# A change to a kernel

A Trainium2 kernel in raw Bass. Each change is traced through the code before it is run; then its result is given, and at the end why.

## The inputs

From the reference program:

~~~python
kernel_name = 'mk_gnn_ffn_d2_gnn_r32_b489b9'
~~~

The reference program's inputs, by name, type and shape:

~~~text
x: float32 [3125, 256]
src: int32 [50000]
dst: int32 [50000]
L0_gnn_W_lin: float32 [256, 256]
L0_gnn_b_lin: float32 [256]
L0_gnn_W_gat: float32 [256, 256]
L0_gnn_attn_l: float32 [8, 32]
L0_gnn_attn_r: float32 [8, 32]
L0_gnn_gat_bias: float32 [256]
L0_ffn_W_fx: float32 [256, 512]
L0_ffn_b_fx: float32 [512]
L0_ffn_W_x: float32 [256, 512]
L0_ffn_b_x: float32 [512]
L0_ffn_W_slice: float32 [64, 64]
L0_ffn_b_slice: float32 [64]
L0_ffn_W_q: float32 [64, 64]
L0_ffn_W_k: float32 [64, 64]
L0_ffn_W_v: float32 [64, 64]
L0_ffn_W_out: float32 [512, 256]
L0_ffn_b_out: float32 [256]
L0_ffn_temperature: float32 [1, 8, 1, 1]
L1_gnn_W1: float32 [256, 512]
L1_gnn_b1: float32 [256]
L1_gnn_W2: float32 [256, 256]
L1_gnn_b2: float32 [256]
L1_gnn_w_ih: float32 [768, 256]
L1_gnn_w_hh: float32 [768, 256]
L1_gnn_b_ih: float32 [768]
L1_gnn_b_hh: float32 [768]
L1_gnn_gamma: float32 [256]
L1_gnn_beta: float32 [256]
L1_ffn_Wg: float32 [256, 8]
L1_ffn_bg: float32 [8]
L1_ffn_bias: float32 [8]
L1_ffn_W1: float32 [8, 256, 512]
L1_ffn_b1: float32 [8, 512]
L1_ffn_W2: float32 [8, 512, 256]
L1_ffn_b2: float32 [8, 256]
~~~

## The kernel

This version passes the check below. Parts that the changes do not touch are left out, as marked.

~~~python
from contextlib import ExitStack
import concourse.bass as bass
from concourse import mybir
from concourse.alu_op_type import AluOpType as ALU
ACT = mybir.ActivationFunctionType
F32 = mybir.dt.float32
I32 = mybir.dt.int32
AX = mybir.AxisListType.X
DVE, SP = mybir.EngineType.DVE, mybir.EngineType.SP
PE, ACTE = mybir.EngineType.PE, mybir.EngineType.Activation
P = 128
N = 3125
NT = -(-N // P)
NP = NT * P
TAIL = N - (NT - 1) * P
D = 256
# ... lines 17 to 26 left out
SH, SD = 8, 64
SI = SH * SD
PAIRS = SH // 2
NE, ED = 8, 512
EK = ED // P
U = 5
GROUPS = NT // U
BIG = 1.0e30
EPS = 1e-5
RW = 2 + 2 * H1
# ... lines 37 to 56 left out
    def sb(name, shape, dtype=F32):
        return ctx.enter_context(nc.sbuf_tensor(tag + name, shape, dtype))
    def sem(name):
        handle = nc.alloc_semaphore(name=tag + name)
        k.semaphores.append(handle)
        return handle
# ... lines 63 to 99 left out
def load_weights(k, sp, sem, pairs):
    for dst, src in pairs:
        sp.dma_start(dst, src).then_inc(sem, 16)
    return 16 * len(pairs)
# ... lines 104 to 107 left out
        self.placed, self.scattering, self.sent = sem("send_placed"), sem("scattering"), [sem("sent0"), sem("sent1")]
# ... lines 109 to 139 left out
def staggered(engine, stages):
    deepest = max(lag for _, lag in stages)
    first = deepest + 4 + (NT - deepest) % 4
# ... lines 143 to 153 left out
def row(v):
    return v.rearrange("(a d) -> a d", a=1)
def across(v):
    return row(v).to_broadcast([P, v.shape[0]])
def chunks(w):
    return w.rearrange("(c p) n -> p c n", p=P)
def setup(k):
    nc, t = k.nc, k.t
    ctx, sb, sem = phase(k)
    with ctx:
# ... lines 164 to 171 left out
        with nc.Block() as block:
# ... lines 173 to 188 left out
            def _(pool):
# ... lines 190 to 206 left out
                nc.gpsimd.affine_select(out=k.ident[:], in_=k.ident[:], compare_op=ALU.not_equal, fill=1.0,
                                        base=0, pattern=[[-1, P]], channel_multiplier=1).then_inc(made2, 1)
                nc.gpsimd.affine_select(out=k.tri_incl[:], in_=k.tri_incl[:], compare_op=ALU.is_ge, fill=0.0,
                                        base=0, pattern=[[1, P]], channel_multiplier=-1).then_inc(made2, 1)
                nc.gpsimd.affine_select(out=k.tri_strict[:], in_=k.tri_strict[:], compare_op=ALU.is_ge, fill=0.0,
                                        base=-1, pattern=[[1, P]], channel_multiplier=-1).then_inc(made2, 1)
                nc.gpsimd.affine_select(out=k.mask[:, NT - 1:NT], in_=k.mask[:, NT - 1:NT], compare_op=ALU.is_ge,
                                        fill=0.0, base=TAIL - 1, pattern=[[0, 1]],
                                        channel_multiplier=-1).then_inc(made2, 1)
# ... lines 216 to 236 left out
def sort_pass(k, shift, buckets):
    nc, t = k.nc, k.t
    ctx, sb, sem = phase(k)
    with ctx:
        bkt_i, bkt = sb("bucket_i", [P, EC], I32), sb("bucket", [P, EC])
        scan, part, pos = sb("scan", [P, EC]), sb("part", [P, EC]), sb("pos", [P, EC])
        counts, total, before = sb("counts", [P, P]), sb("total", [P, P]), sb("before", [P, P])
        sender = Sender(k, sb, sem)
        dve_step, source_set, counted, summed, placed, tallied, scanned, scattered, reloaded = (
# ... lines 246 to 309 left out
def edge_tables(k, sb, sem):
# ... lines 311 to 324 left out
        sem(s) for s in ("counted", "summed", "tiles_ready", "cum_ready", "grid_ready", "table_ready"))
    def number(pool):
# ... lines 327 to 329 left out
        step = Steps(dve, dve_step)
# ... lines 331 to 333 left out
        for n, (key, base, start, tile) in enumerate(((k.dst_i, k.base_dst, k.start_dst, k.tile_dst),
                                                      (k.src_i, k.base_src, k.start_src, k.tile_src))):
# ... lines 336 to 395 left out
def gat_tables(k):
    nc, t = k.nc, k.t
    ctx, sb, sem = phase(k)
    C = 2 * D + 2 * H1
    with ctx:
# ... lines 401 to 418 left out
        with nc.Block() as block:
# ... lines 420 to 442 left out
            def _(dve):
# ... lines 444 to 463 left out
                def leave(i, o):
                    bank, xsl = 2 + 2 * (o % 2), k.xs[:, bass.ts(i, D)]
# ... lines 466 to 538 left out
def gat_scores(k):
    nc, t = k.nc, k.t
    ctx, sb, sem = phase(k)
    W = 14
    with ctx:
        number, count, total = edge_tables(k, sb, sem)
# ... lines 545 to 554 left out
        landed = [sem("landed0"), sem("landed1")]
# ... lines 556 to 558 left out
        with nc.Block() as block:
# ... lines 560 to 586 left out
            def _(dve):
# ... lines 588 to 610 left out
                tail, head, first, final = (turned[:, n, :] for n in range(4))
                linked, reach, back, run, cin, cout = (line[:, n, :] for n in range(6))
# ... lines 613 to 648 left out
SLOTS = BATCH * BSETS
# ... lines 650 to 656 left out
def gat_edges(k):
    nc, t = k.nc, k.t
    ctx, sb, sem = phase(k)
    W = D + H1
    with ctx:
        acc = sb("acc", [P, NT * W])
        rec, rows = sb("rec", [P, SLOTS, RW], I32), sb("rows", [P, SLOTS, D])
# ... lines 664 to 673 left out
        placed, hot_made, hot_turned, hot_copied, expanded, scored, shifted, raised, weighted, exp_done, multiplied, added = (
            sem(s) for s in ("placed", "hot_made", "hot_turned", "hot_copied", "expanded", "scored", "shifted", "raised",
                             "weighted", "exp_done", "multiplied", "added"))
        with nc.Block() as block:
# ... lines 678 to 703 left out
            def _(dve):
# ... lines 705 to 797 left out
                base = step.n
                for i in range(NT):
                    a, xsl, y = acc3[:, i, 0:D], k.xs[:, bass.ts(i, D)], top[:, i % 2, :]
# ... lines 801 to 887 left out
def slice_attention(k):
    nc, t = k.nc, k.t
    ctx, sb, sem = phase(k)
    PD = 2 * SD
    with ctx:
# ... lines 893 to 908 left out
        token, norm = sb("token", [PD, PAIRS, PD]), sb("norm", [PD, PAIRS])
# ... lines 910 to 913 left out
        S = {n: sem(n) for n in (
            "loaded", "zeroed", "dve_step", "act_step", "stats_ready", "sqrt_ready", "fused", "copied", "bias_out",
            "bias_in", "w_ready", "normed", "turned", "turned_copied", "product", "scored", "raised", "weighed",
            "tokens", "soft_turned", "soft_kept", "fixed", "mid_pe", "mid_dve", "mid_act", "cut", "result",
            "added", "peaked", "summed")}
        HALVES = ((0, SD), (SD, PD))
        with nc.Block() as block:
# ... lines 921 to 943 left out
            def _(dve):
# ... lines 945 to 950 left out
                nc.vector.tensor_tensor(sl_row[:], k.ps[0:SH, 2, 0:SD], b_slice[:], ALU.add).then_inc(S["copied"], 1)
# ... lines 952 to 958 left out
                nc.vector.memset(token[:], 0.0).then_inc(S["fixed"], 1)
# ... lines 960 to 965 left out
                def norm_row(i, o):
                    if not isinstance(i, int) or i >= 4:
                        dve.wait_ge(S["turned"], i - 3)
                    nc.vector.tensor_scalar(xn[:, o, :], k.xs[:, bass.ts(i, D)], mv[:, 0, bass.ds(i, 1)],
                                            mv[:, 4, bass.ds(i, 1)], ALU.subtract, ALU.mult).then_inc(S["normed"], 1)
                def raise_scores(i, o):
# ... lines 972 to 982 left out
                    nc.vector.tensor_tensor(s3, s3, peak[:, o, :].unsqueeze(2).to_broadcast([P, SH, SD]),
                                            ALU.subtract).then_inc(S["raised"], 1)
                def divide(i, o):
                    s3 = soft[:, o, :].rearrange("p (h g) -> p h g", g=SD)
                    dve.wait_ge(S["weighed"], i + 1)
# ... lines 988 to 1037 left out
                with dve.Fori(0, GROUPS) as g:
                    for u in range(U):
                        i = g * U + u
                        dve.wait_ge(S["result"], i + 1)
                        xsl = k.xs[:, bass.ts(i, D)]
                        nc.vector.tensor_tensor(xsl, xsl, k.ps[:, u % 2, 0:D], ALU.add).then_inc(S["cut"], 1)
                        dve.wait_ge(S["cut"], NT + i + 1)
                        nc.vector.tensor_tensor(xsl, xsl, b_out[:], ALU.add).then_inc(S["added"], 1)
            @block.scalar
            def _(act):
                emit_sqrt(k, act, mv, S["stats_ready"], S["sqrt_ready"])
                def copy_turned(i, o):
# ... lines 1050 to 1052 left out
                    nc.scalar.copy(xt[:, o, :], k.ps[:, 0, 0:D]).then_inc(S["turned_copied"], 1)
                def exponents(i, o):
                    act.wait_ge(S["raised"], i + 1)
                    nc.scalar.activation(soft[:, o, :], soft[:, o, :], ACT.Exp).then_inc(S["weighed"], 1)
# ... lines 1057 to 1066 left out
                with act.Fori(0, GROUPS) as g:
                    for u in range(U):
                        i = g * U + u
                        act.wait_ge(S["result"], g * U)
# ... lines 1071 to 1073 left out
            def _(pe):
# ... lines 1075 to 1080 left out
                nc.tensor.matmul(k.ps[0:SH, 2, 0:SD], b_x[:], w_slice[:], start=True, stop=True).then_inc(S["fused"], 1)
# ... lines 1082 to 1146 left out
                with pe.Fori(0, GROUPS) as g:
                    for u in range(U):
                        i = g * U + u
                        pe.wait_ge(S["act_step"], i + 1)
                        pe.wait_ge(S["added"], i - 1 if u >= 2 else g * U)
# ... lines 1152 to 1155 left out
def message_tables(k):
    nc, t = k.nc, k.t
    ctx, sb, sem = phase(k)
    with ctx:
        w, b1 = sb("w", [P, KC, 2 * D]), sb("b1", [P, D])
# ... lines 1161 to 1167 left out
        with nc.Block() as block:
# ... lines 1169 to 1182 left out
            def _(dve):
# ... lines 1184 to 1186 left out
                def norm_row(i, o):
                    if not isinstance(i, int) or i >= 4:
                        dve.wait_ge(turned, i - 3)
                    nc.vector.tensor_scalar(xn[:, o, :], k.xs[:, bass.ts(i, D)], mv[:, 0, bass.ds(i, 1)],
                                            mv[:, 4, bass.ds(i, 1)], ALU.subtract, ALU.mult).then_inc(normed, 1)
# ... lines 1192 to 1199 left out
            def _(act):
                emit_sqrt(k, act, mv, stats_ready, sqrt_ready)
                def keep_turned(i, o):
# ... lines 1203 to 1205 left out
                    nc.scalar.copy(xt[:, o, :], k.ps[:, o % 2, 0:D]).then_inc(turned_copied, 1)
# ... lines 1207 to 1226 left out
def message_edges(k):
    nc, t = k.nc, k.t
    ctx, sb, sem = phase(k)
    W = D + 1
    with ctx:
        acc = k.sums
        rec, rows = sb("rec", [P, SLOTS, 2], I32), sb("rows", [P, SLOTS, D])
# ... lines 1234 to 1239 left out
        placed, hot_made, hot_turned, hot_copied, expanded, raised, silu_done, multiplied, added, prepared = (
            sem(s) for s in ("placed", "hot_made", "hot_turned", "hot_copied", "expanded", "raised", "silu_done", "multiplied",
                             "added", "prepared"))
        with nc.Block() as block:
            @block.sync
            def _(sp):
                with sp.Fori(0, BODIES) as g:
                    for part in range(SLOTS // 8):
                        _, start = nc.values_load_multi_w_load_instructions(
                            k.start_src[0:1, bass.ds(g * SLOTS + part * 8, 8)], engines=(SP,), min_val=0, max_val=EP)
                        for n in range(8):
                            s = part * 8 + n
                            sp.wait_ge(raised, g * BSETS + s // BATCH + 1)
                            sp.dma_start(rec[:, s, :], t["rec_src"][bass.ds(start[n], P), :]).then_inc(rec_landed[s], 16)
            @block.gpsimd
            def _(pool):
                with pool.Fori(0, BODIES) as g:
                    for s in range(SLOTS):
                        pool.wait_ge(rec_landed[s], 16 * (g + 1))
                        pool.sem_inc(started, 1)
                        nc.gpsimd.indirect_dma_start(
                            rows[:, s, :], None, t["msg_rows"][:, :],
                            bass.IndirectOffsetOnAxis(ap=rec[:, s, 0:1], axis=0)).then_inc(row_landed[s], 16)
            @block.vector
            def _(dve):
                dve.sem_inc(raised, BSETS)
# ... lines 1266 to 1268 left out
                def find_places(g, c):
# ... lines 1270 to 1272 left out
                    nc.vector.tensor_tensor(places[:, c % 2, :], rec[:, s0:s0 + BATCH, 1].bitcast(F32),
                                            k.base_src[:, bass.ds(B * BATCH, BATCH)], ALU.subtract).then_inc(placed, 1)
# ... lines 1275 to 1282 left out
                def add_rows(g, c):
# ... lines 1284 to 1294 left out
                    last.then_inc(raised, 1)
# ... lines 1296 to 1332 left out
            def _(act):
# ... lines 1334 to 1340 left out
                def body(g, first, last):
                    if first:
                        copy_turned(0, 0)
                    for c in range(BSETS):
# ... lines 1345 to 1348 left out
                        act.wait_ge(raised, g * BSETS + c + 1 + BSETS)
# ... lines 1350 to 1353 left out
            def _(pe):
# ... lines 1355 to 1363 left out
                def expand(g, c, tile):
                    B = g * BSETS + c
                    pe.wait_ge(hot_copied, B + 1)
                    pe.wait_ge(raised, B + BSETS)
# ... lines 1368 to 1398 left out
def gated_update(k):
    nc, t = k.nc, k.t
    ctx, sb, sem = phase(k)
    W, G = D + 1, 3 * D
    FR = mybir.dt.float32r
    with ctx:
        w_hh, w_ih = sb("w_hh", [P, KC, G]), sb("w_ih", [P, KC, G])
        w2, b2 = sb("w2", [P, KC, D]), sb("b2", [P, KC])
# ... lines 1407 to 1411 left out
        inv, full = sb("inv", [P, NT]), sb("full", [P, NT])
# ... lines 1413 to 1422 left out
        S = {n: sem(n) for n in names}
        sums3 = k.sums[:].rearrange("p (i c) -> p i c", c=W)
        outv = k.new_rows
        with nc.Block() as block:
# ... lines 1427 to 1435 left out
            def _(pool):
# ... lines 1437 to 1441 left out
                nc.gpsimd.tensor_tensor(w_hh_l[:], w_hh[:], w_hh_h[:].bitcast(F32), ALU.subtract).then_inc(S["w_split"], 1)
                def add_beta(i, o):
                    pool.wait_ge(S["normed"], i + 1)
                    pool.sem_inc(S["adding"], 1)
                    xsl = k.xs[:, bass.ts(i, D)]
                    nc.gpsimd.tensor_tensor(xsl, xsl, beta[:], ALU.add)
                staggered(pool, [(add_beta, 0)])
                with pool.Fori(0, GROUPS) as g:
                    pool.wait_ge(S["layer_normed"], g + 1)
                    pool.sem_inc(S["adding"], 1)
# ... lines 1452 to 1456 left out
            def _(dve):
# ... lines 1458 to 1466 left out
                for n in range(2 * KC):
                    cols = slice(0, 2 * D) if n % 2 == 0 else slice(2 * D, G)
                    dve.wait_ge(S["w_high"], n + 1)
                    nc.vector.tensor_tensor(w_in_l[:, n // 2, cols], k.ps[:, n, 0:cols.stop - cols.start],
                                            w_in_h[:, n // 2, cols].bitcast(F32), ALU.subtract).then_inc(S["w_ready"], 1)
                dve.wait_ge(S["w_high"], 2 * KC + 1)
                nc.vector.tensor_tensor(bias_l[:], bias[:], bias_h[:].bitcast(F32), ALU.subtract).then_inc(S["w_ready"], 1)
# ... lines 1474 to 1483 left out
                def low_part(i, slot):
                    o = slot % 2
                    dve.wait_ge(S["turned_copied"], i + 1)
                    nc.vector.tensor_tensor(both_l[:, o, :, :], k.ps[:, o, :].rearrange("p (a b) -> p a b", b=P),
                                            both_h[:, o, :, :].bitcast(F32), ALU.subtract).then_inc(S["halved"], 1)
                def update(i, slot):
# ... lines 1490 to 1504 left out
                    nc.vector.tensor_scalar(outv[:, bass.ts(i, D)], new[:, o, :], 1.0, None,
                                            ALU.mult).then_inc(S["finished"], 1)
                staggered(dve, [(prepare, 0), (low_part, 1), (update, 2)])
                dve.wait_ge(S["finished"], NT)
# ... lines 1509 to 1516 left out
                with dve.Fori(0, GROUPS) as g:
                    dve.wait_ge(S["times_gamma"], g + 1)
                    for u in range(U):
                        xsl = k.xs[:, bass.ts(g * U + u, D)]
                        last = nc.vector.tensor_tensor(xsl, xsl, outv[:, bass.ts(g * U + u, D)], ALU.add)
                    last.then_inc(S["residual_added"], 1)
                dve.wait_ge(S["residual_added"], GROUPS)
            @block.scalar
            def _(act):
                emit_sqrt(k, act, mv, S["stats_ready"], S["sqrt_ready"])
                act.wait_ge(S["fused"], 1)
                for n in range(2 * KC):
                    cols = slice(0, 2 * D) if n % 2 == 0 else slice(2 * D, G)
                    nc.scalar.copy(w_in_h[:, n // 2, cols], k.ps[:, n, 0:cols.stop - cols.start]).then_inc(S["w_high"], 1)
                act.wait_ge(S["bias_whole"], 2)
                nc.scalar.copy(bias_h[:], bias[:]).then_inc(S["w_high"], 1)
                def copy_turned(i, slot):
# ... lines 1534 to 1538 left out
                    nc.scalar.copy(ones_t[:, o, :], k.ps[0:3, 6, 0:P]).then_inc(S["turned_copied"], 1)
                def gates(i, slot):
                    o = slot % 2
                    act.wait_ge(S["product"], i + 1)
                    if not isinstance(i, int) or i >= 2:
                        act.wait_ge(S["finished"], i - 1)
# ... lines 1545 to 1550 left out
            def _(pe):
# ... lines 1552 to 1577 left out
                def products(i, slot):
# ... lines 1579 to 1583 left out
                    def product(out, parts, cols, bias_cols):
                        first = True
                        for at, w_h, w_l in parts:
                            for c in range(KC):
                                x_h, x_l = both_h[:, o, at + c, :], both_l[:, o, at + c, :]
                                for x, w in ((x_h, w_h), (x_h, w_l), (x_l, w_h)):
                                    nc.tensor.matmul(out, x, w[:, c, cols], start=first, stop=False)
                                    first = False
# ... lines 1592 to 1598 left out
GS = 2 * P
EG = 2 * N // GS + NE
EG = EG + (-EG) % 4
SLOT_TILES = 2 * EG
assert EG % 4 == 0 and 2 * SLOT_TILES <= 512 and SLOT_TILES <= P
def grouped(engine, one):
    for n in range(4):
        one(n, n, 0)
    with engine.Fori(1, EG // 4 - 1) as q:
        for n in range(4):
            one(q * 4 + n, n, q)
    for n in range(EG - 4, EG):
        one(n, n % 4, EG // 4 - 1)
def experts(k):
    nc, t = k.nc, k.t
# ... lines 1614 to 1627 stand in the diff
        best = sb("best", [P, 6, NT])
        ends = sb("ends", [P, 6, NE])
        ends_i = sb("ends_i", [P, NE], I32)
        who = sb("who", [1, EG + 4], I32)
        spot_i, part_i = sb("spot_i", [P, 2 * NT], I32), sb("part_i", [P, 2, 2 * NT], I32)
        spot_f = sb("spot_f", [P, 2, 2 * NT])
        value = sb("value", [P, 2, 2 * NT])
# ... lines 1635 to 1641 stand in the diff
        y = sb("y", [P, 2, 2, D])
        spare = rows[:].rearrange("p s u d -> p (s u d)")
        HOTS, HIGHS = 2 * B5 * P, B5 * SLOT_TILES
        low_hot = spare[:, 0:HOTS].rearrange("p (b n c) -> p b n c", b=2, n=B5)
        high_hot = spare[:, HOTS:HOTS + HIGHS].rearrange("p (n c) -> p n c", n=B5)
# ... lines 1647 to 1662 stand in the diff
        with nc.Block() as block:
# ... lines 1664 to 1740 stand in the diff
                emit_norm(k, dve, st, mv, S["stats_ready"], S["sqrt_ready"], step)
                step(nc.vector.tensor_scalar(rank[:], k.iota[:, 0:NE], -1.0, float(NE), ALU.mult, ALU.add))
                def norm_row(i, o):
                    if not isinstance(i, int) or i >= 4:
                        dve.wait_ge(S["turned"], i - 3)
                        dve.wait_ge(stored[o], (i - o) * 4)
# ... lines 1747 to 1754 stand in the diff
                def same(v):
                    return v[:].unsqueeze(1).to_broadcast([P, NT, NE])
                step(nc.vector.tensor_tensor(logit[:], k.ps[:, 7, 0:NT * NE].rearrange("p (i e) -> p i e", e=NE),
                                             same(b_gate), ALU.add))
                step(nc.vector.tensor_tensor(logit[:], logit[:], same(g_bias), ALU.add))
                for hot, top in ((one, best[:, 0, :]), (two, best[:, 1, :])):
                    step(nc.vector.tensor_reduce(top, logit[:], AX, ALU.max))
                    step(nc.vector.tensor_tensor(eq[:], logit[:], spread(top), ALU.is_equal))
                    step(nc.vector.tensor_tensor(eq[:], eq[:], same(rank), ALU.mult))
# ... lines 1764 to 1768 left out
                nc.vector.tensor_tensor(best[:, 3, :], best[:, 1, :], best[:, 0, :], ALU.subtract).then_inc(S["gap"], 1)
                step(nc.vector.tensor_tensor(eq[:], one[:], two[:], ALU.add))
                nc.vector.tensor_tensor(eq[:], eq[:], spread(k.mask[:]), ALU.mult).then_inc(S["chosen"], 1)
                dve.wait_ge(S["gap_exp"], 1)
                step(nc.vector.tensor_scalar(best[:, 4, :], best[:, 3, :], 1.0, None, ALU.add))
                step(nc.vector.reciprocal(best[:, 4, :], best[:, 4, :]))
# ... lines 1775 to 1781 stand in the diff
                count, upto, groups, group_end, shift = (ends[:, n, :] for n in range(5))
                step(nc.vector.tensor_copy(cum, total))
                step(nc.vector.tensor_reduce(count, cum, AX, ALU.add))
                step(nc.vector.tensor_tensor_scan(cum.rearrange("p e i -> p (e i)"), k.ones_e[:, 0:NT * NE],
                                                  cum.rearrange("p e i -> p (e i)"), 0.0, ALU.mult, ALU.add))
                step(nc.vector.tensor_copy(upto, cum[:, :, NT - 1]))
                step(nc.vector.tensor_tensor(cum, cum, total, ALU.subtract))
                step(nc.vector.tensor_scalar(groups, count, float(GS - 1), None, ALU.add))
# ... lines 1790 to 1802 left out
                nc.vector.tensor_copy(who[:, 0:EG], slot_f[0:1, 0, 0:EG]).then_inc(S["experts_known"], 1)
# ... lines 1804 to 1814 left out
                for b in range(2 * NT // B5):
                    cols = slice(b * B5, (b + 1) * B5)
# ... lines 1817 to 1820 left out
                    step(nc.vector.tensor_tensor(high_hot, iota_h[:].unsqueeze(1).to_broadcast([P, B5, SLOT_TILES]),
                                                 spot_f[:, 1, cols].unsqueeze(2).to_broadcast([P, B5, SLOT_TILES]),
                                                 ALU.is_equal))
                    for v in range(2):
                        last = nc.vector.tensor_tensor(
                            moving[b % 2][:, :, v, :], high_hot,
                            value[:, v, cols].unsqueeze(2).to_broadcast([P, B5, SLOT_TILES]), ALU.mult)
                    last.then_inc(S["list_made"], 1)
                    dve.wait_ge(S["list_made"], b + 1)
                dve.wait_ge(S["listed"], 1)
# ... lines 1831 to 1844 stand in the diff
                                            x_h[:, s % 2].bitcast(F32), ALU.subtract).then_inc(S["x_low"], 1)
                def low_weights(g, s):
                    e = expert_of(DVE, g)
                    dve.wait_ge(S["w1_high"], g + 1)
                    nc.vector.tensor_tensor(
                        now_l[:, s % 2].rearrange("p c n -> p (c n)"),
                        w1[:].rearrange("p e c n -> p (e c n)")[:, bass.ds(e * (KC * ED), KC * ED)],
                        now_h[:, s % 2].rearrange("p c n -> p (c n)").bitcast(F32), ALU.subtract).then_inc(S["w1_low"], 1)
                def low_hidden(g, s):
# ... lines 1854 to 1865 stand in the diff
                        dve.wait_ge(S["based"], 2 * g + (u + 1))
                        nc.vector.tensor_scalar(y[:, s % 2, u, :], y[:, s % 2, u, :], slot_w[:, bass.ds(g * 2 + u, 1)],
                                                None, ALU.mult).then_inc(S["weighed"], 1)
                def one_group(g, s, q):
                    if not isinstance(g, int) or g < EG - 1:
                        low_rows(g + 1, s + 1)
# ... lines 1872 to 1882 stand in the diff
                def keep_turned(i, o):
                    act.wait_ge(S["turned"], i + 1)
                    if not isinstance(i, int) or i >= 4:
# ... lines 1886 to 1897 stand in the diff
                        act.wait_ge(S["hidden"], EK * (g - 1))
                    nc.scalar.copy(x_h[:, s % 2], k.ps[:, s % 2, :].rearrange("p (c n) -> p c n", n=GS)).then_inc(
                        S["x_high"], 1)
                def high_weights(g, s):
                    e = expert_of(ACTE, g)
                    if not isinstance(g, int) or g >= 2:
                        act.wait_ge(S["hidden"], EK * (g - 1))
                    nc.scalar.copy(now_h[:, s % 2].rearrange("p c n -> p (c n)"),
                                   w1[:].rearrange("p e c n -> p (e c n)")[:, bass.ds(e * (KC * ED), KC * ED)]).then_inc(
                                       S["w1_high"], 1)
                def raise_hidden(g, s):
                    e = expert_of(ACTE, g)
                    for m in range(EK):
                        act.wait_ge(S["hidden"], EK * g + (m + 1))
                        if m == 0 and (not isinstance(g, int) or g >= 1):
                            act.wait_ge(S["hidden_low"], g)
                        nc.scalar.activation(active[:, m, :], k.ps[:, 2 + m, 0:GS], ACT.Relu,
                                             bias=b1[:, bass.ds(e * EK + m, 1)]).then_inc(S["raised"], 1)
                    if not isinstance(g, int) or g >= 2:
                        act.wait_ge(S["projected"], 2 * (g - 1))
                    act.wait_ge(S["raised"], EK * (g + 1))
                    nc.scalar.copy(hid_h[:, s % 2], active[:]).then_inc(S["hidden_high"], 1)
                def one_group(g, s, q):
                    if not isinstance(g, int) or g < EG - 1:
                        high_rows(g + 1, s + 1)
                        high_weights(g + 1, s + 1)
                    raise_hidden(g, s)
                high_weights(0, 0)
                high_rows(0, 0)
# ... lines 1927 to 1933 stand in the diff
                        pe.wait_ge(S["turned_copied"], i - 1)
                    for c in range(KC):
                        last = nc.tensor.transpose(k.ps[:, o % 2, bass.ts(c, P)], xn[:, o, bass.ts(c, P)], k.ident[:])
                    last.then_inc(S["turned"], 1)
                def gate(i, o):
                    pe.wait_ge(S["turned_copied"], i + 1)
                    for c in range(KC):
                        last = nc.tensor.matmul(k.ps[:, 7, bass.ts(i, NE)], xt[:, o, c, :], w_gate[:, c, :],
# ... lines 1942 to 1945 left out
                flat = eq[:].rearrange("p i e -> p (i e)")
                nc.tensor.matmul(k.ps[:, 4, 0:NT * NE], k.tri_strict[:], flat, start=True, stop=True)
                nc.tensor.matmul(k.ps[:, 5, 0:NT * NE], k.ones[:], flat, start=True, stop=True).then_inc(S["ranked"], 1)
                lists = 2 * NT // B5
                for b in range(lists):
                    pe.wait_ge(S["list_made"], b + 1)
                    for n in range(B5):
                        last = nc.tensor.matmul(
                            k.ps[:, 6, 0:2 * SLOT_TILES], low_hot[:, b % 2, n, :],
                            moving[b % 2][:, n].rearrange("p v n -> p (v n)"),
                            start=b == 0 and n == 0, stop=b == lists - 1 and n == B5 - 1)
# ... lines 1957 to 1963 stand in the diff
                        pe.wait_ge(S["x_low"], g - 1)
                    for u in range(2):
                        for c in range(KC):
                            last = nc.tensor.transpose(k.ps[:, s % 2, c * GS + u * P:c * GS + (u + 1) * P],
                                                       rows[:, s % 4, u, bass.ts(c, P)], k.ident[:])
                    last.then_inc(S["rows_turned"], 1)
                def hidden(g, s):
                    pe.wait_ge(S["x_low"], g + 1)
                    pe.wait_ge(S["w1_low"], g + 1)
                    for m in range(EK):
                        if not isinstance(g, int) or g >= 1:
                            pe.wait_ge(S["raised"], EK * (g - 1) + (m + 1))
                        for c in range(KC):
                            w_h, w_l = (w[:, s % 2, c, bass.ts(m, P)] for w in (now_h, now_l))
                            for w, x in ((w_h, x_h), (w_h, x_l), (w_l, x_h)):
                                last = nc.tensor.matmul(k.ps[:, 2 + m, 0:GS], w, x[:, s % 2, c, :],
                                                        start=c == 0 and x is x_h and w is w_h,
                                                        stop=c == KC - 1 and w is w_l)
# ... lines 1982 to 1987 stand in the diff
                            pe.wait_ge(S["based"], 2 * (g - 1) + (u + 1))
                        for m in range(EK):
                            a_h, a_l = (x[:, s % 2, m, bass.ts(u, P)] for x in (hid_h, hid_l))
                            w_h, w_l = (w[:].rearrange("p e m d -> p (e m d)")[:, bass.ds(e * (EK * D) + m * D, D)]
                                        for w in (w2_h, w2_l))
# ... lines 1993 to 1995 left out
                        last.then_inc(S["projected"], 1)
# ... lines 1997 to 2008 left out
        def sb(name, shape, dtype=F32):
            return ctx.enter_context(nc.sbuf_tensor(name, shape, dtype))
        k = Kept(nc, t)
        k.ps = ctx.enter_context(nc.psum_tensor("banks", [P, 8, 512], F32))
        k.xs = sb("xs", [P, NT * D])
        k.ident, k.ones = sb("ident", [P, P]), sb("ones", [P, P])
        k.tri_incl, k.tri_strict = sb("tri_incl", [P, P]), sb("tri_strict", [P, P])
        k.iota, k.mask = sb("iota", [P, P]), sb("mask", [P, NT])
# ... lines 2017 to 2022 left out
    def sb(name, shape, dtype=F32):
        return edges.enter_context(nc.sbuf_tensor(name, shape, dtype))
# ... lines 2025 to 2047 left out
_LAYOUT = {
# ... lines 2049 to 2066 left out
    "w_gate": ("L1_ffn_Wg", lambda a: a), "b_gate": ("L1_ffn_bg", lambda a: a),
    "gate_bias": ("L1_ffn_bias", lambda a: a),
    "e_w1": ("L1_ffn_W1", lambda a: a), "e_b1_cols": ("L1_ffn_b1", lambda a: a.reshape(NE * EK, P).T),
    "e_w2": ("L1_ffn_W2", lambda a: a), "e_b2": ("L1_ffn_b2", lambda a: a),
}
# ... lines 2072 to 2078 stand in the diff
    import concourse.bacc as bacc
    from concourse.bass_utils import run_bass_kernel_spmd as run
    nc = bacc.Bacc("TRN2", target_bir_lowering=False, num_devices=1)
# ... lines 2082 to 2091 left out
~~~

## The check

Each version is built for the chip and then run in the instruction-level simulator with its race detector on. The run must end, and the outputs must be finite and agree with the reference within bounds. A version can fail by a data race, a semaphore race, a deadlock, NaN or inf, wrong values, a read of memory that it has not written, or a refusal by the build. The simulator fills memory that was never written with NaN and refuses most reads of bytes that still belong to an earlier tile.

## Change 1, to the kernel above

~~~diff
--- before.py
+++ after.py
@@ -1614,14 +1614,15 @@
     ctx, sb, sem = phase(k)
     FR = mybir.dt.float32r
     B5 = 5
+    TOK = U * P
     with ctx:
         w1 = sb("w1", [P, NE, KC, ED])
         w2_h, w2_l = sb("w2_h", [P, NE, EK, D], FR), sb("w2_l", [P, NE, EK, D], FR)
         now_h, now_l = sb("now_h", [P, 2, KC, ED], FR), sb("now_l", [P, 2, KC, ED], FR)
         b1, b2 = sb("b1", [P, NE * EK]), sb("b2", [P, NE * D])
         w_gate, b_gate, g_bias = sb("w_gate", [P, KC, NE]), sb("b_gate", [P, NE]), sb("g_bias", [P, NE])
-        rank, cap, iota_h = sb("rank", [P, NE]), sb("cap", [P, 2]), sb("iota_h", [P, SLOT_TILES])
-        number = sb("number", [P, NT])
+        rank, cap, iota_h = sb("rank", [P, NE]), sb("cap", [P, SLOT_TILES]), sb("iota_h", [P, SLOT_TILES])
+        number = sb("number", [P, 2 * NT])
         st, mv = sb("st", [P, NT * 6]), sb("mv", [P, 5, NT])
         xn, xt = sb("xn", [P, 4, D]), sb("xt", [P, 4, KC, P])
         logit, eq, one, two, spot = (sb(n, [P, NT, NE]) for n in ("logit", "eq", "one", "two", "spot"))
@@ -1635,7 +1636,6 @@
         slot_f, slot_w = sb("slot_f", [P, 3, SLOT_TILES]), sb("slot_w", [P, SLOT_TILES])
         take, give = sb("take", [P, SLOT_TILES], I32), sb("give", [P, SLOT_TILES], I32)
         rows = sb("rows", [P, 4, 2, D])
-        take_now, give_now = sb("take_now", [P, 4, 2], I32), sb("give_now", [P, 2, 2], I32)
         x_h, x_l = sb("x_h", [P, 2, KC, GS], FR), sb("x_l", [P, 2, KC, GS], FR)
         active = sb("active", [P, EK, GS])
         hid_h, hid_l = sb("hid_h", [P, 2, EK, GS], FR), sb("hid_l", [P, 2, EK, GS], FR)
@@ -1647,16 +1647,21 @@
         who_f = spare[:, 0:EG * NE].rearrange("p (g e) -> p g e", e=NE)
         moving = [a.rearrange("p a b -> p (a b)")[:, 0:2 * HIGHS].rearrange("p (n v c) -> p n v c", n=B5, v=2)
                   for a in (active[:], xt[:].rearrange("p o c n -> p o (c n)"))]
+        PART_SIZE = 2 * U * D
+        last_part = [a[:, n * PART_SIZE:(n + 1) * PART_SIZE].rearrange("p (c i d) -> p c i d", c=2, i=U) for a, n in (
+            [(w1[:].rearrange("p e c n -> p (e c n)"), n) for n in range(3)] +
+            [(w2_h[:].bitcast(F32).rearrange("p e c n -> p (e c n)"), n) for n in range(2)])]
         cum = logit[:].rearrange("p i e -> p (i e)").rearrange("p (e i) -> p e i", e=NE)
         names = ("gate_loaded", "w1_loaded", "filled", "dve_step", "stats_ready", "sqrt_ready", "normed", "turned",
                  "turned_copied", "gated", "gap", "gap_exp", "chosen", "ranked", "listed", "list_made", "list_used",
                  "lists_ready", "experts_known", "w2_high", "w2_low", "rows_turned", "x_high", "x_low", "w1_high", "w1_low",
-                 "hidden", "raised", "hidden_high", "hidden_low", "projected", "based", "weighed", "scattering", "scattered",
-                 "seeded", "copied_out", "gathering", "started")
+                 "hidden", "raised", "hidden_high", "hidden_low", "projected", "based", "weighed", "copied_out", "finished", "started")
         S = {n: sem(n) for n in names}
         w2_loaded = [sem(f"w2_loaded{e}") for e in range(NE)]
         stored = [sem(f"stored{o}") for o in range(4)]
         landed = [sem(f"landed{s}") for s in range(4)]
+        scattered = [sem(f"scattered{s}") for s in range(2)]
+        back = [sem(f"back{g}") for g in range(GROUPS)]
         def expert_of(engine, g):
             return nc.values_load_multi_w_load_instructions(
                 who[0:1, bass.ds(g, 1)], engines=(engine,), min_val=0, max_val=NE - 1)[1][0]
@@ -1664,77 +1669,68 @@
             @block.sync
             def _(sp):
                 load_weights(k, sp, S["gate_loaded"], [
-                    (w_gate[:], chunks(t["w_gate"])), (b_gate[:], across(t["b_gate"])), (g_bias[:], across(t["gate_bias"])),
-                    (b1[:], t["e_b1_cols"]), (b2[:], row(t["e_b2"].rearrange("e d -> (e d)")).to_broadcast([P, NE * D]))])
-                sp.dma_start(t["acc_rows"][0:NP, :].rearrange("(i p) d -> p i d", p=P),
-                             k.xs[:].rearrange("p (i d) -> p i d", d=D)).then_inc(S["seeded"], 16)
-                sp.wait_ge(S["filled"], 1)
-                sp.dma_start(t["acc_rows"][NP:NP + GS, :].rearrange("(u p) d -> p u d", p=P), y[:, 0, :, :]).then_inc(
-                    S["seeded"], 16)
+                    (w_gate[:], chunks(t["w_gate"])), (b_gate[:], across(t["b_gate"])), (g_bias[:], across(t["gate_bias"]))])
                 for e in range(NE):
                     sp.dma_start(w2_l[:, e].bitcast(F32), chunks(t["e_w2"][e])).then_inc(w2_loaded[e], 16)
                 def store(i, o):
                     sp.wait_ge(S["normed"], i + 1)
                     sp.dma_start(t["xn_rows"][bass.ts(i, P), :], xn[:, o, :]).then_inc(stored[o], 16)
                 staggered(sp, [(store, 0)])
+                load_weights(k, sp, S["w1_loaded"], [
+                    (b1[:], t["e_b1_cols"]), (b2[:], row(t["e_b2"].rearrange("e d -> (e d)")).to_broadcast([P, NE * D]))])
                 for e in range(NE):
                     sp.dma_start(w1[:, e], chunks(t["e_w1"][e])).then_inc(S["w1_loaded"], 16)
-                sp.wait_ge(S["scattered"], 32 * EG)
-                flat = "n d -> (n d)"
-                sp.dma_start(t["out"].rearrange(flat).rearrange("(p c) -> p c", p=P),
-                             t["acc_rows"][0:N, :].rearrange(flat).rearrange("(p c) -> p c", p=P)).then_inc(
-                                 S["copied_out"], 16)
-                sp.wait_ge(S["copied_out"], 16)
+                for s in range(2):
+                    sp.wait_ge(scattered[s], 16 * EG)
+                for g in range(GROUPS):
+                    a = g * TOK
+                    for c in range(2):
+                        sp.dma_start(last_part[g][:, c], t["expert_rows"][c * NP + a:c * NP + a + TOK, :].rearrange(
+                            "(i p) d -> p i d", p=P)).then_inc(back[g], 16)
+                for g in range(GROUPS):
+                    sp.wait_ge(S["finished"], 2 * g + 2)
+                    full = U if g < GROUPS - 1 else U - 1
+                    a = g * U
+                    sp.dma_start(t["out"][a * P:(a + full) * P, :].rearrange("(i p) d -> p i d", p=P),
+                                 k.xs[:, a * D:(a + full) * D].rearrange("p (i d) -> p i d", d=D)).then_inc(
+                                     S["copied_out"], 16)
+                sp.dma_start(t["out"][(NT - 1) * P:N, :], k.xs[0:TAIL, (NT - 1) * D:]).then_inc(S["copied_out"], 16)
+                sp.wait_ge(S["copied_out"], 16 * (GROUPS + 1))
             @block.gpsimd
             def _(pool):
-                nc.gpsimd.memset(y[:, 0, :, :], 0.0).then_inc(S["filled"], 1)
-                nc.gpsimd.iota(number[:], pattern=[[P, NT]], base=1, channel_multiplier=1,
+                nc.gpsimd.iota(number[:], pattern=[[NP, 2], [P, NT]], base=1, channel_multiplier=1,
                                allow_small_or_imprecise_dtypes=True).then_inc(S["filled"], 1)
-                nc.gpsimd.iota(cap[:], pattern=[[P, 2]], base=NP + 1, channel_multiplier=1,
+                nc.gpsimd.iota(cap[:], pattern=[[P, SLOT_TILES]], base=2 * NP + 1, channel_multiplier=1,
                                allow_small_or_imprecise_dtypes=True).then_inc(S["filled"], 1)
                 nc.gpsimd.iota(iota_h[:], pattern=[[1, SLOT_TILES]], base=0, channel_multiplier=0,
                                allow_small_or_imprecise_dtypes=True).then_inc(S["filled"], 1)
-                for e in range(NE):
-                    pool.wait_ge(w2_loaded[e], 16)
-                    nc.gpsimd.tensor_copy(w2_h[:, e], w2_l[:, e].bitcast(F32)).then_inc(S["w2_high"], 1)
-                    pool.wait_ge(S["w2_high"], e + 1)
-                    nc.gpsimd.tensor_tensor(w2_l[:, e], w2_l[:, e].bitcast(F32), w2_h[:, e].bitcast(F32),
-                                            ALU.subtract).then_inc(S["w2_low"], 1)
                 pool.wait_ge(S["lists_ready"], 1)
                 for o in range(4):
                     pool.wait_ge(stored[o], 16 * len(range(o, NT, 4)))
-                pool.wait_ge(S["seeded"], 32)
-                def gather(g, s):
-                    if not isinstance(g, int) or g >= 4:
+                def gather(g):
+                    if g >= 4:
                         pool.wait_ge(S["rows_turned"], g - 3)
-                    nc.gpsimd.tensor_copy(take_now[:, s, :], take[:, bass.ds(g * 2, 2)]).then_inc(S["gathering"], 1)
-                    pool.wait_ge(S["gathering"], g + 1)
                     pool.sem_inc(S["started"], 1)
                     for u in range(2):
                         nc.gpsimd.indirect_dma_start(
-                            rows[:, s, u, :], None, t["xn_rows"][:, :],
-                            bass.IndirectOffsetOnAxis(ap=take_now[:, s, u:u + 1], axis=0)).then_inc(landed[s], 16)
-                def scatter(g, s):
-                    pool.wait_ge(S["weighed"], 2 * g + 2)
-                    if not isinstance(g, int) or g >= 1:
-                        pool.wait_ge(S["scattered"], 32 * g)
-                    nc.gpsimd.tensor_copy(give_now[:, s % 2, :], give[:, bass.ds(g * 2, 2)]).then_inc(S["scattering"], 1)
-                    pool.wait_ge(S["scattering"], g + 1)
-                    pool.sem_inc(S["started"], 1)
+                            rows[:, g % 4, u, :], None, t["xn_rows"][:, :],
+                            bass.IndirectOffsetOnAxis(ap=take[:, 2 * g + u:2 * g + u + 1], axis=0)).then_inc(landed[g % 4], 16)
+                def scatter(g):
                     for u in range(2):
+                        pool.wait_ge(S["weighed"], 2 * g + u + 1)
+                        pool.sem_inc(S["started"], 1)
                         nc.gpsimd.indirect_dma_start(
-                            t["acc_rows"][:, :], bass.IndirectOffsetOnAxis(ap=give_now[:, s % 2, u:u + 1], axis=0),
-                            y[:, s % 2, u, :], None, compute_op=ALU.add).then_inc(S["scattered"], 16)
-                def step(g, s, q):
-                    if not isinstance(g, int) or g < EG - 3:
-                        gather(g + 3, (s + 3) % 4)
-                    if not isinstance(g, int) or g >= 2:
-                        scatter(g - 2, (s + 2) % 4)
+                            t["expert_rows"][:, :], bass.IndirectOffsetOnAxis(ap=give[:, 2 * g + u:2 * g + u + 1], axis=0),
+                            y[:, g % 2, u, :], None).then_inc(scattered[g % 2], 16)
                 for g in range(3):
-                    gather(g, g)
-                grouped(pool, step)
+                    gather(g)
+                for g in range(EG):
+                    if g < EG - 3:
+                        gather(g + 3)
+                    if g >= 2:
+                        scatter(g - 2)
                 for g in range(EG - 2, EG):
-                    scatter(g, g % 4)
+                    scatter(g)
             @block.vector
             def _(dve):
                 step = Steps(dve, S["dve_step"])
@@ -1747,8 +1743,14 @@
                     nc.vector.tensor_scalar(xn[:, o, :], k.xs[:, bass.ts(i, D)], mv[:, 0, bass.ds(i, 1)],
                                             mv[:, 4, bass.ds(i, 1)], ALU.subtract, ALU.mult).then_inc(S["normed"], 1)
                 staggered(dve, [(norm_row, 0)])
-                dve.wait_ge(S["gate_loaded"], 80)
-                dve.wait_ge(S["filled"], 4)
+                def low_second(first, last):
+                    for e in range(first, last):
+                        dve.wait_ge(S["w2_high"], e + 1)
+                        nc.vector.tensor_tensor(w2_l[:, e], w2_l[:, e].bitcast(F32), w2_h[:, e].bitcast(F32),
+                                                ALU.subtract).then_inc(S["w2_low"], 1)
+                low_second(0, NE // 2)
+                dve.wait_ge(S["gate_loaded"], 48)
+                dve.wait_ge(S["filled"], 3)
                 dve.wait_ge(S["gated"], NT)
                 def spread(v):
                     return v.unsqueeze(2).to_broadcast([P, NT, NE])
@@ -1775,7 +1777,7 @@
                 step(nc.vector.tensor_tensor(best[:, 5, :], best[:, 3, :], best[:, 4, :], ALU.mult))
                 for c in range(2):
                     cols = slice(c * NT, (c + 1) * NT)
-                    step(nc.vector.tensor_tensor(value[:, 0, cols], number[:], k.mask[:], ALU.mult))
+                    step(nc.vector.tensor_tensor(value[:, 0, cols], number[:, cols], k.mask[:], ALU.mult))
                     step(nc.vector.tensor_tensor(value[:, 1, cols], best[:, 4 + c, :], k.mask[:], ALU.mult))
                 dve.wait_ge(S["ranked"], 1)
                 total = k.ps[:, 5, 0:NT * NE].rearrange("p (i e) -> p e i", e=NE)
@@ -1831,14 +1833,15 @@
                 token, empty = slot_f[:, 1, :], slot_f[:, 2, :]
                 step(nc.vector.tensor_scalar(token, k.ps[:, 6, 0:SLOT_TILES], -1.0, None, ALU.add))
                 step(nc.vector.tensor_copy(slot_w[:], k.ps[:, 6, SLOT_TILES:2 * SLOT_TILES]))
-                step(nc.vector.tensor_scalar(take[:], token, 0.0, None, ALU.max))
                 step(nc.vector.tensor_scalar(empty, token, 0.0, None, ALU.is_lt))
-                step(nc.vector.tensor_tensor(empty.rearrange("p (g u) -> p g u", u=2),
-                                             empty.rearrange("p (g u) -> p g u", u=2),
-                                             cap[:].unsqueeze(1).to_broadcast([P, EG, 2]), ALU.mult))
-                nc.vector.tensor_tensor(give[:], token, empty, ALU.add).then_inc(S["lists_ready"], 1)
+                step(nc.vector.tensor_tensor(empty, empty, cap[:], ALU.mult))
+                step(nc.vector.tensor_tensor(give[:], token, empty, ALU.add))
+                step(nc.vector.tensor_scalar(empty, token, float(NP), float(-NP), ALU.is_ge, ALU.mult))
+                step(nc.vector.tensor_tensor(token, token, empty, ALU.add))
+                nc.vector.tensor_scalar(take[:], token, 0.0, None, ALU.max).then_inc(S["lists_ready"], 1)
                 dve.wait_ge(S["lists_ready"], 1)
-                dve.wait_ge(S["w1_loaded"], 16 * NE)
+                low_second(NE // 2, NE)
+                dve.wait_ge(S["w1_loaded"], 16 * (NE + 2))
                 def low_rows(g, s):
                     dve.wait_ge(S["x_high"], g + 1)
                     nc.vector.tensor_tensor(x_l[:, s % 2], k.ps[:, s % 2, :].rearrange("p (c n) -> p c n", n=GS),
@@ -1854,12 +1857,13 @@
                     dve.wait_ge(S["hidden_high"], g + 1)
                     nc.vector.tensor_tensor(hid_l[:, s % 2], active[:], hid_h[:, s % 2].bitcast(F32),
                                             ALU.subtract).then_inc(S["hidden_low"], 1)
-                def weigh(g, s):
+                def weigh(g, s, q):
                     e = expert_of(DVE, g)
+                    free = 64 * q + 32 * (s // 2)
                     for u in range(2):
                         dve.wait_ge(S["projected"], 2 * g + (u + 1))
                         if u == 0 and (not isinstance(g, int) or g >= 2):
-                            dve.wait_ge(S["scattered"], 32 * (g - 1))
+                            dve.wait_ge(scattered[s % 2], free)
                         nc.vector.tensor_tensor(y[:, s % 2, u, :], k.ps[:, 6 + u, 0:D], b2[:, bass.ds(e * D, D)],
                                                 ALU.add).then_inc(S["based"], 1)
                     for u in range(2):
@@ -1872,11 +1876,17 @@
                         low_weights(g + 1, s + 1)
                     low_hidden(g, s)
                     if not isinstance(g, int) or g >= 1:
-                        weigh(g - 1, s + 3)
+                        weigh(g - 1, (s + 3) % 4, q if s else q - 1)
                 low_rows(0, 0)
                 low_weights(0, 0)
                 grouped(dve, one_group)
-                weigh(EG - 1, (EG - 1) % 4)
+                weigh(EG - 1, 3, EG // 4 - 1)
+                for g in range(GROUPS):
+                    dve.wait_ge(back[g], 32)
+                    xsl = k.xs[:, g * U * D:(g + 1) * U * D].rearrange("p (i d) -> p i d", d=D)
+                    for c in range(2):
+                        nc.vector.tensor_tensor(xsl, xsl, last_part[g][:, c], ALU.add).then_inc(S["finished"], 1)
+                        dve.wait_ge(S["finished"], 2 * g + (c + 1))
             @block.scalar
             def _(act):
                 emit_sqrt(k, act, mv, S["stats_ready"], S["sqrt_ready"])
@@ -1886,12 +1896,14 @@
                         act.wait_ge(S["gated"], i - 3)
                     nc.scalar.copy(xt[:, o, :, :], k.ps[:, o % 2, 0:D].rearrange("p (c n) -> p c n", n=P)).then_inc(
                         S["turned_copied"], 1)
+                for e in range(NE):
+                    act.wait_ge(w2_loaded[e], 16)
+                    nc.scalar.copy(w2_h[:, e], w2_l[:, e].bitcast(F32)).then_inc(S["w2_high"], 1)
                 staggered(act, [(keep_turned, 0)])
                 act.wait_ge(S["gap"], 1)
                 nc.scalar.activation(best[:, 3, :], best[:, 3, :], ACT.Exp).then_inc(S["gap_exp"], 1)
-                act.wait_ge(S["gate_loaded"], 80)
                 act.wait_ge(S["experts_known"], 1)
-                act.wait_ge(S["w1_loaded"], 16 * NE)
+                act.wait_ge(S["w1_loaded"], 16 * (NE + 2))
                 def high_rows(g, s):
                     act.wait_ge(S["rows_turned"], g + 1)
                     if not isinstance(g, int) or g >= 2:
@@ -1927,7 +1939,7 @@
                 grouped(act, one_group)
             @block.tensor
             def _(pe):
-                pe.wait_ge(S["gate_loaded"], 80)
+                pe.wait_ge(S["gate_loaded"], 48)
                 def turn(i, o):
                     pe.wait_ge(S["normed"], i + 1)
                     if not isinstance(i, int) or i >= 2:
@@ -1957,7 +1969,6 @@
                     last.then_inc(S["list_used"] if b < lists - 1 else S["listed"], 1)
                 pe.wait_ge(S["experts_known"], 1)
                 pe.wait_ge(S["lists_ready"], 1)
-                pe.wait_ge(S["w2_low"], NE)
                 def turn_rows(g, s, ring):
                     pe.wait_ge(landed[s % 4], 32 * ring)
                     if not isinstance(g, int) or g >= 2:
@@ -1982,6 +1993,8 @@
                         last.then_inc(S["hidden"], 1)
                 def project(g, s):
                     e = expert_of(PE, g)
+                    if isinstance(g, int) and g == 0:
+                        pe.wait_ge(S["w2_low"], NE)
                     pe.wait_ge(S["hidden_low"], g + 1)
                     for u in range(2):
                         if not isinstance(g, int) or g >= 1:
@@ -2072,7 +2085,7 @@
 _TABLES = {
     "gat_rows": ((NP, D), F32), "el_rows": ((NP, H1), F32),
     "rec_gat": ((ER, RW), I32), "rec_src": ((ER, 2), I32), "rec_sort": ((EP, 2), I32), "msg_rows": ((NP, D), F32),
-    "slice_bias": ((SH, SD), F32), "xn_rows": ((NP, D), F32), "acc_rows": ((NP + 2 * P, D), F32),
+    "slice_bias": ((SH, SD), F32), "xn_rows": ((NP, D), F32), "expert_rows": ((2 * NP + SLOT_TILES * P, D), F32),
 }
 def kernel(**inputs):
     import numpy as np
~~~

### Trace

1. The hunks, in order.
 - Setup: adds `TOK = 640`; `cap` becomes [P, 64] and `number` [P, 50]; `take_now` and `give_now` go.
 - Views and semaphores: `last_part` lies over `w1` and `w2_h`; `scattered` becomes two semaphores; `back` (5) and `finished` are new; `seeded`, `scattering` and `gathering` go.
 - SP: no seeding, b1/b2 move to `w1_loaded`, and the tail reads `expert_rows` and writes `out` from `k.xs`.
 - Pool: iotas change, the w2 split leaves, the loop is unrolled in Python, and scatters are plain writes.
 - DVE: `low_second`, new list arithmetic, `weigh` with `q`, final additions.
 - ACT: copies w2_h, with new thresholds.
 - PE: gate threshold 48; the `w2_low` wait moves into `project`.
 - Tables: `expert_rows` has 2·NP + 64·P rows.

2. Constants: NT = 25, NP = 3200, TAIL = 53, EG = 24 + 8 = 32, SLOT_TILES = 64, GROUPS = U = 5, KC = 2. SBUF growth is 248 + 100 bytes less the removed 48, which is small, so the sum is skipped.

3. Do the new indices fit? `number` holds 1 + 3200c + 128i + p. An occupied slot gives token = 3200c + row. An empty slot gives -1, and `cap` adds 6401 + 128t + p, so give = 6400 + 128t + p, at most 14591 in a table of 14592 rows. Every empty slot has its own row, and each (choice, token) pair occurs once. The Trainium skill's DMA page requires unique indices within one scatter; that holds. For `take`, token 3200 gives (1)·(-3200), so 0; token 6324 gives 3124; -1 becomes 0 by the max. All are in range. `give` is computed before `token` and `empty` are overwritten, and each goes through `step`.

4. Load counts. `gate_loaded` has three loads, 48. `w1_loaded` has 2 + 8 loads, 160 = 16·(NE + 2). `filled` has three iotas. ACT reads b1 after the 160 and DVE reads b2 after it. These agree.

5. Can the moved w2 split cycle? SP issues the w2_l loads before any wait on `normed`. ACT waits `w2_loaded[e]`, copies, then runs `keep_turned`. DVE's `norm_row` waits on PE, and PE on ACT, whose copies need only loads. `low_second(0, 4)` needs w2_high up to 4, and `low_second(4, 8)` follows the lists. Is w2_l overwritten while ACT reads it? `dve.wait_ge(S["w2_high"], e + 1)` closes that. PE needs both halves: `if isinstance(g, int) and g == 0` waits for 8. `grouped` passes integers for its first four groups, so a `project(0, ...)` gets a Python zero. The lines that call it are left out.

6. Gather ring. `gather(4)` waits rows_turned 1, which frees slot 0. `gather(31)` waits 28, when group 27, the last user of slot 3, is turned. Each trip adds 32 to `landed[g % 4]`, matching `32 * ring`. The offsets come straight from `take`, which is never rewritten after `lists_ready`.

7. Scatter ring. Group g needs group g-2's two scatters: 32·(g//2). With g = 4q + s, `free = 64 * q + 32 * (s // 2)` is that number. At g = 2: 32. At g = 15 (q 3, s 3): 224 = 32·7. At g = 31: 448 + 32 = 480 = 32·15. The caller's `q if s else q - 1` gives s = 3, q - 1 at the boundary, correct. Can a later increment meet the wait early? Group g's own scatters wait for `weighed`, which follows this wait, so only earlier groups of that parity contribute. The final total is 16 groups · 32 = 512 = 16·EG.

8. Do `give` rows of two unordered scatters meet? By step 3 all rows differ across groups as well, so no bytes are shared. The earlier wait between groups was needed for accumulation and is not needed here.

9. Reuse of weights. A part is 2560 floats. `w1` has 8192 per partition and holds three (7680); `w2_h` has 8192 and holds two (5120). SP writes them after both `scattered` totals. Those follow the last `weighed`, which follows the last `projected`, which in turn follows `hidden_low`, `w1_low` and `w1_high`. All readers have finished.

10. Final additions and stores. `back[g]` receives two DMAs, 32. `finished` reaches 2g + 2 per group, and SP waits for it. Group 4 stores tiles 20 to 23, rows 2560 to 3071, then `k.xs[0:TAIL, ...]` stores rows 3072 to 3124. Increments are 6·16 = 96, equal to the last wait. `k.xs` still holds the residual, because `norm_row` only reads it.

11. Who writes the bytes that the `last_part` DMAs read? For g = 4, a = 2560, and the slices are rows 2560 to 3199 for c = 0 and rows 5760 to 6399 for c = 1. Are rows 3125 to 3199 and 6325 to 6399 written? The only printed writer of `expert_rows` is the scatter by `give`.
 - A row below 6400 is named only when `value[:, 0, cols]` is nonzero, and that value is `number * k.mask`.
 - `k.mask` in its last column is kept only where TAIL - 1 - p ≥ 0, so it is 0 for p = 53 to 127. `eq` is multiplied by the same mask.
 - Empty slots go to 6400 and above.
 So 75 rows of each half have no writer on any routing.

12. Did the old code meet this? It seeded `acc_rows[0:NP]` from `k.xs` and the spare rows from zeroed `y`, and it copied out only `acc_rows[0:N]`. The change removes both seedings and reads all 640 rows. The read is a plain SP DMA into partitions 53 to 127 of tile 24's part. `nc.vector.tensor_tensor(xsl, xsl, last_part[g][:, c], ALU.add)` then runs over all 128 partitions, so the unwritten values also enter `k.xs`.

13. Does anything keep them harmless? The last store takes only partitions 0 to 52, and lanes do not mix in an elementwise add, so `out` itself stays clean. The read of unwritten DRAM still happens, and the check counts such a read as a failure. The declaration of the tables is in left-out lines; if the tables arrive filled, the read would be harmless. Nothing printed fills `expert_rows`.

14. Weighing. Semaphore counts, ring arithmetic, indices and buffer reuse all close. One finding remains: the group 4 reload reads 150 rows that no instruction wrote. It occurs on every schedule. It is met at the reload DMA, before the addition would carry a NaN onward. The forecast is a failure by a read of unwritten memory, with some doubt because the rows never reach `out` and the table's declaration is unseen.

Verdict before the run: it reads memory that it has not written, or goes out of bounds (chance of passing: 42 in 100).

### Result

The version produced NaN or inf.

~~~text
NonfiniteError: tab_expert_rows has 19200 nan elements, 11.71875%
~~~

## Trying a fix

Steps 11 and 12 found this. The 19200 NaN elements of `tab_expert_rows` are 75 rows times 256, and 11.71875% of 640 times 256: one group 4 reload DMA. The repair must load tile 24 only up to `TAIL`.

~~~diff
--- before.py
+++ after.py
@@ -1685,7 +1685,12 @@
                 for g in range(GROUPS):
                     a = g * TOK
+                    whole = U if g < GROUPS - 1 else U - 1
                     for c in range(2):
-                        sp.dma_start(last_part[g][:, c], t["expert_rows"][c * NP + a:c * NP + a + TOK, :].rearrange(
-                            "(i p) d -> p i d", p=P)).then_inc(back[g], 16)
+                        sp.dma_start(last_part[g][:, c, 0:whole, :],
+                                     t["expert_rows"][c * NP + a:c * NP + a + whole * P, :].rearrange(
+                                         "(i p) d -> p i d", p=P)).then_inc(back[g], 16)
+                        if whole < U:
+                            sp.dma_start(last_part[g][0:TAIL, c, U - 1, :],
+                                         t["expert_rows"][c * NP + (NT - 1) * P:c * NP + N, :]).then_inc(back[g], 16)
                 for g in range(GROUPS):
                     sp.wait_ge(S["finished"], 2 * g + 2)
@@ -1883,5 +1888,5 @@
                 weigh(EG - 1, 3, EG // 4 - 1)
                 for g in range(GROUPS):
-                    dve.wait_ge(back[g], 32)
+                    dve.wait_ge(back[g], 32 if g < GROUPS - 1 else 64)
                     xsl = k.xs[:, g * U * D:(g + 1) * U * D].rearrange("p (i d) -> p i d", d=D)
                     for c in range(2):
~~~

Group 4 now reads rows 2560 to 3124 and 5760 to 6324, all named by the scatters. Its four DMAs give `back[4]` 64, which the new wait asks for. Partitions 53 to 127 of tile 24's part keep finite, already written `w2_h` values; the addition puts them only in padding of `k.xs` that no store takes. The remaining risk is a fault hidden behind the stopped reload, in the additions or the stores. Chance of passing: 86 in 100.

The patched version passed the check.

The run confirms that reading tile 24 only up to `TAIL`, with 64 for `back[4]`, satisfies the check; it was not run on a chip. The patch cures the fault for the check by removing the unwritten read. It gives up the uniform reload: group 4 takes four DMAs. The addition still covers 128 partitions and puts old `w2_h` values into padding of `k.xs`. The word "must" before the patch is too strong: writing the padding rows of `expert_rows` before the reload would also remove the unwritten read.

## Why change 1 failed

Of a float32 table that does not arrive filled, a plain DMA may read only rows that some instruction has written, even where the values are never stored. The rule comes from the check, which fills unwritten memory with NaN. Before the change the seeding from `k.xs` wrote all of `acc_rows[0:NP]`, and the copy out stopped at row N. The change has no seeding, and its reload for group 4 reads rows 3125 to 3199 and 6325 to 6399 of `expert_rows`, which no scatter names. On a chip `out` would be unharmed, since the add is per partition and the last store takes `k.xs[0:TAIL, ...]` (not run).

On a chip. Only the checker objects to this; by the code and the pages no harm to the result on a chip follows (not run).

The trace in hindsight. Step 11 decided it, by asking who writes the padding rows; steps 12 and 13 followed the values to the unstored partitions. The doubt in step 13, "if the tables arrive filled", is settled: the rows held NaN when read. The run reports this read as NaN or inf, where the verdict had named a read of unwritten memory; the fault is the same. The message counts the rows of one slice, half of the 150 in step 14. Step 5 left the callers of `project` unseen, and step 13 left the table declarations unseen. The patched version, which keeps those parts, supports the closures in steps 3 to 9 in the simulator only; of step 10 it changes the count for group 4 from 32 to 64.

To carry over. When a change replaces a seeded table by one filled only through a masked scatter, compare the full row range of each reload with the rows the scatter can name, padding rows of the last tile included, even if they are never stored to the output.
